# A change to a kernel

A Trainium2 kernel in raw Bass. Each change is traced through the code before it is run; then its result is given, and at the end why.

## The inputs

From the reference program:

~~~python
kernel_name = 'mk_metaformer_d1_conv_nhwc256_r2_c9ecb4'
~~~

The reference program's inputs, by name, type and shape:

~~~text
x: float32 [16, 32, 32, 128]
L0_conv_w1: float32 [1, 1, 128, 32]
L0_conv_b1: float32 [1, 1, 1, 32]
L0_conv_w2: float32 [3, 3, 128, 32]
L0_conv_b2: float32 [1, 1, 1, 32]
L0_conv_w3: float32 [1, 1, 128, 1]
L0_conv_b3: float32 [1, 1, 1, 1]
L0_ffn_W_gat: float32 [128, 16]
L0_ffn_att_src: float32 [4, 4]
L0_ffn_att_dst: float32 [4, 4]
L0_ffn_b_gat: float32 [16]
L0_ffn_ln_gamma: float32 [16]
L0_ffn_ln_beta: float32 [16]
L0_ffn_W1: float32 [4, 128, 256]
L0_ffn_b1: float32 [4, 256]
L0_ffn_W2: float32 [4, 256, 128]
L0_ffn_b2: float32 [4, 128]
L0_ffn_edge_index: int32 [2, 524288]
~~~

## The kernel

This version passes the check below. Parts that the changes do not touch are left out, as marked.

~~~python
from contextlib import ExitStack
from itertools import chain, islice
import concourse.bass as bass
from concourse import mybir
F32, I32, BF16 = mybir.dt.float32, mybir.dt.int32, mybir.dt.bfloat16
ALU, ACT, AX = mybir.AluOpType, mybir.ActivationFunctionType, mybir.AxisListType
P = 128
N_IMG, IMG_H, IMG_W, C = 16, 32, 32, 128
M = N_IMG * IMG_H * IMG_W
E = 524288
HEADS, EXPERTS = 4, 4
HE = HEADS * EXPERTS
HID = 2 * C
GROUPS, IMGS = 4, 4
TILES = IMGS * IMG_H * IMG_W // P
CHUNK = 512
CHUNKS = TILES * P // CHUNK
TPC = CHUNK // P
PADH, PADW = IMG_H + 2, IMG_W + 2
QUAD = 32
TAPS = [(dy, dx) for dy in range(3) for dx in range(3)]
FFN_CHUNKS = M // CHUNK
ROW = E // P
LISTS = 2
LROW = ROW // LISTS
LIST = E // LISTS
SRC_BITS = 14
KEY_BIAS = 512
REAL_END, VALID_END = M, 2 * M
BLOCKS = LROW // P
LEVELS = 7
BANK_T = 4
EVACS = BLOCKS // BANK_T
STRIDE = 64
PIVOTS = LROW // STRIDE
SHARE = 8
SPAN = 3
WINDOW = SPAN * STRIDE
GROUPS_OF_NODES = 2 * P // SHARE
WIN_COLS = 8
WIN_BUFS, PAIR_J = 2, 2
PIV_BATCH = 4
PIV_BATCHES = PIVOTS // PIV_BATCH
WIN_BATCHES = GROUPS_OF_NODES // WIN_COLS
RUN = 64
WIDTH = HEADS + HE
COLS = 8
TRIPS = LROW // (2 * COLS)
PER_TRIP = 2 * COLS * P
MID_TRIPS = 20
EARLY_TRIPS = 31
MIDDLE = EARLY_TRIPS + 1
SPREAD_TRIPS = 33
ALL_TRIPS = MIDDLE + SPREAD_TRIPS
PAY_BLOCKS = LISTS * TRIPS * 2
PAY_ROWS = (PAY_BLOCKS + 2 * ALL_TRIPS) * COLS * P
SLOTS = 24
NODES = 4
NODE_GROUPS = P // NODES
RING = 4
SUPERS = NODE_GROUPS // RING
WIDE = RING * NODES
TERMS = SLOTS + 1
PASSES = LISTS * NODE_GROUPS
NEG = -1e30
STEPS = [(23, 3), (44, 8), (44, 8), (44, 8)]
AHEAD, BETWEEN, AFTER_SWAPS, COUNTING = 12, 1, 1, 2
FIRST_CHUNKS = AHEAD + BETWEEN + AFTER_SWAPS + COUNTING
ROUND_MAGIC = 12582912.0
def trips_before(n):
    return MIDDLE + (SPREAD_TRIPS * (n + 1) >> 5)
def issued_before(n):
    ahead = lambda i: min(ALL_TRIPS, trips_before(i) + 1) if i >= 0 else MIDDLE
    return ahead(n) - ahead(n - 1)
def key_bits_as_float(j):
    import numpy as np
    return float(np.array((j + KEY_BIAS) << SRC_BITS, np.int32).view(np.float32))
def program(nc, x, w1, b1, w2, b2, w3, b3, w_gat, att_src, att_dst, b_gat, ln_gamma, ln_beta,
            ffn_w1, ffn_b1, ffn_w2, ffn_b2, edge_index, out):
    ctx = ExitStack()
    with ctx:
        def sb(name, shape, dt=F32):
            return ctx.enter_context(nc.sbuf_tensor(name, shape, dt))
        def ps(name, shape, dt=F32):
            return ctx.enter_context(nc.psum_tensor(name, shape, dt))
        def sem(name):
            return ctx.enter_context(nc.semaphore(name))
        def bc(ap, axis, shape):
            return ap.unsqueeze(axis).to_broadcast(shape)
        x1_dram = nc.dram_tensor("x1_dram", [M, C], F32).ap()
        node_dram = nc.dram_tensor("node_dram", [M, WIDTH], F32).ap()
        adst_dram = nc.dram_tensor("adst_dram", [M, HEADS], F32).ap()
        keys_dram = [nc.dram_tensor(f"keys_dram{a}", [LIST + WINDOW], F32).ap() for a in range(LISTS)]
        ye_dram = nc.dram_tensor("ye_dram", [FFN_CHUNKS, P, TPC * CHUNK], F32).ap()
        payload = nc.dram_tensor("payload", [PAY_ROWS, WIDTH], F32).ap()
        KA, KB, KC = sb("KA", [P, ROW]), sb("KB", [P, ROW]), sb("KC", [P, ROW])
        XT = sb("XT", [P, M])
        XG = sb("XG", [P, TILES * C])
        ARENA_A = sb("ARENA_A", [P, IMGS * PADH * PADW])
        ARENA_D = sb("ARENA_D", [P, IMGS * PADH * PADW])
        ARENA_Y = sb("ARENA_Y", [P, 4 * CHUNK])
        x_tiles = XG[:, :].rearrange("p (t c) -> p t c", c=C)
        A1 = ARENA_A[:, :].rearrange("p (i a b) -> p i a b", i=IMGS, b=PADW)
        Y = [ARENA_Y[:, i * CHUNK:(i + 1) * CHUNK].rearrange("p (t c) -> p t c", c=C) for i in range(2)]
        YT = [ARENA_Y[:, (2 + i) * CHUNK:(3 + i) * CHUNK] for i in range(2)]
        HH = ARENA_A[:, 0:8 * CHUNK].rearrange("p (m n) -> p m n", n=CHUNK)
        YE = [ARENA_D[:, h * 2048:(h + 1) * 2048].rearrange("p (t n) -> p t n", n=CHUNK) for h in range(2)]
        zeros = XT[:, (GROUPS - 1) * TILES * P:(GROUPS - 1) * TILES * P + P * WIDTH]
        node_rows = XG[:, 0:P * WIDTH].rearrange("p (l f) -> p l f", f=WIDTH)
        def node4(arena, at):
            return arena[:, at:at + P * HEADS].rearrange("p (l g) -> p l g", g=HEADS)
        a_dst, run_max, denom = (node4(XG, P * WIDTH + i * P * HEADS) for i in range(3))
        agg = ARENA_Y[:, 0:P * HE].rearrange("p (l f) -> p l f", f=HE)
        tmp16 = KA[:, 0:P * HE].rearrange("p (l f) -> p l f", f=HE)
        tmp_a, tmp_b = node4(KA, P * HE), node4(KA, P * HE + P * HEADS)
        slot_rows = [k[:, at:at + NODES * TERMS * WIDTH].rearrange("p (c k w) -> p c k w", c=NODES, w=WIDTH)
                     for k, at in ((KA, 0), (KC, 320))]
        tail_x = [XG[:, k * CHUNK:(k + 1) * CHUNK].rearrange("p (t c) -> p t c", c=C) for k in range(RING)]
        ye_in = [XT[:, k * TPC * CHUNK:(k + 1) * TPC * CHUNK] for k in range(RING)]
        work = KB[:, LROW:]
        e_buf = work[:, 0:NODES * TERMS * HEADS]
        exps = e_buf.rearrange("p (c k g) -> p c k g", c=NODES, g=HEADS)
        unused = work[:, 400:400 + NODES * SLOTS].rearrange("p (c k) -> p c k", k=SLOTS)
        g4 = [work[:, 496 + WIDE * i:496 + WIDE * (i + 1)] for i in range(3)]
        den_g, score_g, weight_g, gate_g = (work[:, 544 + 4 * WIDE * i:544 + 4 * WIDE * (i + 1)].rearrange(
            "p (c x) -> p c x", c=WIDE) for i in range(4))
        agg_g, sq_g, greater, equal = (work[:, 800 + HE * WIDE * i:800 + HE * WIDE * (i + 1)].rearrange(
            "p (c f) -> p c f", c=WIDE) for i in range(4))
        starts = ARENA_D[:, 4096:4096 + LISTS * 2 * (P + 1)].rearrange("p (g l) -> p g l", l=P + 1)
        degree = KA[:, 3072:3072 + LISTS * 2 * P].rearrange("p (g l) -> p g l", l=P)
        win_f = KC[:, 320:320 + 2 * P]
        windows = [XG[:, i * WIN_COLS * WINDOW:(i + 1) * WIN_COLS * WINDOW].rearrange("p (c w) -> p c w", w=WINDOW)
                   for i in range(WIN_BUFS)]
        below = KA[:, 0:PAIR_J * WIN_COLS * WINDOW // 2].bitcast(BF16).rearrange(
            "p (j c w) -> p j c w", j=PAIR_J, w=WINDOW)
        hots = [k[:, at:at + PIV_BATCH * 192].bitcast(BF16) for k, at in ((KC, 1216), (XG, 3072))]
        hot_hi = [k[:, 0:PIV_BATCH * 2 * P].rearrange("p (t n) -> p t n", n=2 * P) for k in hots]
        hot_lo = [k[:, PIV_BATCH * 2 * P:].rearrange("p (t n) -> p t n", n=P) for k in hots]
        win_at = KC[:, 832:832 + GROUPS_OF_NODES]
        found = KC[:, 896:896 + WIN_COLS * SHARE].rearrange("p (c j) -> p c j", j=SHARE)
        end_keys = KC[0:1, 1024:1024 + WINDOW]
        ident, ones = sb("ident", [P, P]), sb("ones", [P, P])
        before = sb("before", [P, P])
        signs, part_i = sb("signs", [P, 9]), sb("part_i", [P, 1], I32)
        sign_bits = sb("sign_bits", [P, 8], I32)
        cw1, cw1_blocks = sb("cw1", [P, QUAD]), sb("cw1_blocks", [QUAD, 4, QUAD])
        comp, comp_d = (KC[0:QUAD, i * 1024:i * 1024 + 4 * (P + 4)].rearrange("p (i n) -> p i n", i=4) for i in range(2))
        w3_row, rec_a, rec_b = (KC[:, 2048 + i * P:2048 + (i + 1) * P] for i in range(3))
        E1, e1_bias = sb("E1", [P, P]), sb("e1_bias", [P, 1])
        cw2, cb2 = sb("cw2", [P, 9, QUAD]), sb("cb2", [P, 1])
        w3_col, b3_in = sb("w3_col", [P, 1]), sb("b3_in", [1, P])
        T3, b3_row = sb("T3", [P, P]), sb("b3_row", [1, P])
        node_w = sb("node_w", [P, 2 * HEADS + HE])
        att, att_w = sb("att", [P, 2, HE]), sb("att_w", [P, 2, HE])
        W1, b1c = sb("W1", [P, EXPERTS, HID]), sb("b1c", [P, 8])
        W2, b2r = sb("W2", [P, 8, C]), sb("b2r", [1, EXPERTS * C])
        bn, mean_var = sb("bn", [P, TILES, 6]), sb("mean_var", [P, TILES, 2])
        rstd, rstd1, shift, std = (sb(n, [P, TILES]) for n in ("rstd", "rstd1", "shift", "std"))
        node_out = sb("node_out", [P, TILES, 2 * HEADS + HE])
        key_counts, key_totals = sb("key_counts", [P, 2 * LISTS]), sb("key_totals", [P, 2 * LISTS])
        counts_f, counts_i = sb("counts_f", [1, 8]), sb("counts_i", [1, 8], I32)
        iota_i, iota_f = sb("iota_i", [P, 2 * P], I32), sb("iota_f", [P, 2 * P])
        piv_i, piv_f = sb("piv_i", [P, 3, PIVOTS], I32), sb("piv_f", [P, 2, PIVOTS])
        hist = sb("hist", [P, 2, P])
        counted = hist[:, :, :].rearrange("p g l -> p (g l)")
        cum = KC[:, 576:576 + 2 * P].rearrange("p (g l) -> p g l", l=P)
        hist_tot, hist_off = sb("hist_tot", [P, 2]), sb("hist_off", [P, 2])
        win_i, thresholds = sb("win_i", [P, 2 * P], I32), sb("thresholds", [P, 2 * P])
        last_degree, max_deg = sb("last_degree", [P, P]), sb("max_deg", [P, 1])
        src_buf = [sb(f"src_buf{h}", [P, COLS], I32) for h in range(2)]
        row_buf = [[KC[:, at + h * COLS * WIDTH:at + (h + 1) * COLS * WIDTH].rearrange("p (t f) -> p t f", f=WIDTH)
                    for h in range(2)] for at in (0, 2400, 2720)]
        last_row = sb("last_row", [P, WIDTH])
        slot_iota = sb("slot_iota", [P, SLOTS])
        starts_t, ends_t, degree_t = (sb(n, [P, P]) for n in ("starts_t", "ends_t", "degree_t"))
        starts_x, ends_x = (sb(n, [P, LISTS * P]) for n in ("starts_x", "ends_x"))
        slot_idx = sb("slot_idx", [P, P], I32)
        slot_left = sb("slot_left", [P, NODES])
        extra_idx = sb("extra_idx", [P, NODES], I32)
        short_f, short_i = sb("short_f", [1, NODE_GROUPS]), sb("short_i", [1, NODE_GROUPS], I32)
        lower_i, lower = sb("lower_i", [P, 2, HE], I32), sb("lower", [P, HE])
        gat_par = sb("gat_par", [P, 3, HE])
        beat = sb("beat", [P, P])
        TA = [ps(f"TA{i}", [P, CHUNK]) for i in range(2)]
        MB = [ps(f"MB{i}", [P, CHUNK]) for i in range(2)]
        Z = ps("Z", [P, 2, CHUNK])
        hidden_out = ps("hidden_out", [P, 2, CHUNK])
        PF = [hidden_out[:, i, :] for i in range(2)]
        H = MB[0][:, 0:2 * P].rearrange("p (g l) -> p g l", l=P)
        PO = MB[1]
        def conv_out(i):
            return hidden_out if i % 2 else Z
        names = """weights_in consts edges_in x_in comp_pe comp_dve
            var_ready std_ready norm_ready y_ready xres_ready yt_ready yt_out step1_ready a1_out
            conv_stage rewritten relu_out step3_ready x1_ready node_ready node_out_done node_stored x1_stored
            zeros_stored hid_ready hid_out exp_ready exp_out
            dve_chain counted totals_ready trips_ready
            rows_sorted keys_transposed keys_evacuated keys_stored sources_ready
            hot_ready hist_done hist_tot_ready offsets_ready spread_ready spread_t window_rounds_ready
            starts_ready end_keys_ready end_keys_stored
            boundary_ready max_deg_ready max_deg_t rounds_ready
            extra_idx_ready extra_e_ready extra_e_exp extra_chain
            gpsimd_turns nodes_in init_args init_exps vector_turns sync_turns
            degree_ready starts_turned catch_up_ready slot_idx_ready e_ready e_exp
            score_var score_std logits_ready logits_exp init_done""".split()
        S = {n: sem(n) for n in names}
        extra_gathered = [sem(f"extra_gathered{t}") for t in range(NODES)]
        swap_ready, swapped = ([sem(f"{n}{a}") for a in range(LISTS)] for n in ("swap_ready", "swapped"))
        src_copied, rows_gathered, rows_stored = (
            [[sem(f"{n}{a}{h}") for h in range(2)] for a in range(3)]
            for n in ("src_copied", "rows_gathered", "rows_stored"))
        slots_gathered, slots_used, ye_stored = (
            [sem(f"{n}{h}") for h in range(2)] for n in ("slots_gathered", "slots_used", "ye_stored"))
        tail_in, tail_done, tail_out = ([sem(f"{n}{k}") for k in range(RING)]
                                        for n in ("tail_in", "tail_done", "tail_out"))
        win_in = [[sem(f"win_in{a}{b}") for b in range(WIN_BATCHES)] for a in range(LISTS)]
        win_idx_ready, windows_counted, window_chain = (
            [sem(f"{n}{a}") for a in range(LISTS)] for n in ("win_idx_ready", "windows_counted", "window_chain"))
        block = ctx.enter_context(nc.Block())
        x_groups = x.rearrange("b h w c -> (b h w) c").rearrange("(g t p) c -> g p t c", t=TILES, p=P)
        x1_groups = x1_dram.rearrange("(g t p) c -> g p t c", t=TILES, p=P)
        x1_chunks = x1_dram.rearrange("(s t p) c -> s p t c", t=TPC, p=P)
        out_chunks = out.rearrange("b h w c -> (b h w) c").rearrange("(s t p) c -> s p t c", t=TPC, p=P)
        node_groups = node_dram.rearrange("(g t p) c -> g p t c", t=TILES, p=P)
        adst_groups = adst_dram.rearrange("(g t p) c -> g p t c", t=TILES, p=P)
        listed = payload[0:LISTS * LIST + SLOTS]
        payload_cols = payload.rearrange("(c q t) f -> c q t f", t=COLS, q=P)
        key_windows = [keys.rearrange("(r w) -> r w", w=STRIDE) for keys in keys_dram]
        half = lambda k, a: k[:, a * LROW:(a + 1) * LROW]
        key_cols = [half(KA, a).rearrange("p (c q t) -> p c t q", q=P, t=COLS) for a in range(LISTS)]
        keys_t = [half(KB, a).rearrange("q (p j) -> q j p", j=BLOCKS) for a in range(LISTS)]
        by_head = lambda ap: ap.rearrange("p l (g x) -> p l g x", g=HEADS)
        N_WEIGHTS = 24
        NORMS = GROUPS * 2 * CHUNKS
        def extra_list_trips(eng):
            eng.wait_ge(S["trips_ready"], 1)
            return eng.value_load(counts_i[0:1, 0:1], min_val=1, max_val=TRIPS)
        def extra_list_steps(eng):
            eng.wait_ge(S["rounds_ready"], 1)
            return eng.value_load(counts_i[0:1, 4:5], min_val=1, max_val=PASSES * -(-LIST // SLOTS))
        def catch_up_trips(eng):
            eng.wait_ge(S["catch_up_ready"], 1)
            return eng.value_load(counts_i[0:1, 1:2], min_val=1, max_val=TRIPS)
        def window_rounds(eng, a):
            eng.wait_ge(S["window_rounds_ready"], a + 1)
            return eng.value_load(counts_i[0:1, 2 + a:3 + a], min_val=1, max_val=LIST // WINDOW + 1)
        def swap_quadrants(eng, a, turns=range(3)):
            for n in turns:
                dist = (1, 2, 1)[n]
                eng.wait_ge(swap_ready[a], n + 1)
                for q in range(4):
                    to, frm = QUAD * q, QUAD * (q ^ dist)
                    eng.dma_start(half(KB, a)[to:to + QUAD, :], half(KC if n == 1 else KA, a)[frm:frm + QUAD, :]
                                  ).then_inc(swapped[a], 16)
        def store_keys(eng, a):
            eng.wait_ge(S["rows_sorted"], a + 1)
            eng.dma_start(keys_dram[a][0:LIST].rearrange("(p f) -> p f", p=P), half(KA, a)
                          ).then_inc(S["keys_stored"], 16)
        @block.sync
        def _(sp):
            sp.dma_start(x_tiles, x_groups[0]).then_inc(S["x_in"], 16)
            edge_rows = edge_index.rearrange("a (p f) -> a p f", p=P)
            sp.dma_start(KA[:, :].bitcast(I32), edge_rows[0]).then_inc(S["edges_in"], 16)
            sp.dma_start(KB[:, :].bitcast(I32), edge_rows[1]).then_inc(S["edges_in"], 16)
            loads = [
                (cw1[:, :], w1.rearrange("a b c n -> (a b c) n")),
                (cw1_blocks[:, :, :], w1.rearrange("a b (j k) n -> k (a b j) n", k=QUAD)),
                (comp[:, 0, P:P + 1], b1.rearrange("a b c n -> n (a b c)")),
                (cw2[:, :, :], w2.rearrange("a b c n -> c (a b) n")),
            ] + [(cb2[QUAD * q:QUAD * (q + 1), :], b2.rearrange("a b c n -> n (a b c)")) for q in range(4)] + [
                (w3_row, w3.rearrange("a b c n -> (a b n) c").to_broadcast([P, P])),
                (w3_col[:, :], w3.rearrange("a b c n -> c (a b n)")),
                (b3_in[0:1, 0:1], b3.rearrange("a b c n -> (a b c) n")),
                (node_w[:, HEADS:HEADS + HE], w_gat),
                (att[:, 0, :], att_src.rearrange("a b -> (a b)").unsqueeze(0).to_broadcast([P, HE])),
                (att[:, 1, :], att_dst.rearrange("a b -> (a b)").unsqueeze(0).to_broadcast([P, HE])),
                (W1[:, :, :], ffn_w1.rearrange("e k n -> k e n")),
                (b1c[:, :], ffn_b1.rearrange("e (m p) -> p (e m)", p=P)),
                (W2[:, 0:4, :], ffn_w2[0:2].rearrange("e (k p) n -> p (e k) n", p=P)),
                (W2[:, 4:8, :], ffn_w2[2:4].rearrange("e (k p) n -> p (e k) n", p=P)),
                (b2r[:, 0:2 * C], ffn_b2[0:2].rearrange("e n -> (e n)").unsqueeze(0)),
                (b2r[:, 2 * C:], ffn_b2[2:4].rearrange("e n -> (e n)").unsqueeze(0)),
            ] + [(gat_par[:, i, :], a.unsqueeze(0).to_broadcast([P, HE]))
                 for i, a in enumerate((b_gat, ln_gamma, ln_beta))]
            for dst, src in loads:
                sp.dma_start(dst, src, allow_slow_non_contiguous=True).then_inc(S["weights_in"], 16)
            assert len(loads) == N_WEIGHTS - 1
            sp.wait_ge(S["consts"], 1)
            for a in range(LISTS):
                sp.dma_start(payload[a * LIST:(a + 1) * LIST].rearrange("(a p b) f -> p a (b f)", p=P, b=P),
                             bc(zeros, 1, [P, LIST // (P * P), P * WIDTH])).then_inc(S["zeros_stored"], 16)
            sp.dma_start(payload[LISTS * LIST:LISTS * LIST + SLOTS], zeros[0:SLOTS, 0:WIDTH]).then_inc(S["zeros_stored"], 16)
            for g in range(GROUPS):
                sp.wait_ge(S["x1_ready"], CHUNKS * (g + 1))
                sp.dma_start(x1_groups[g], x_tiles).then_inc(S["x1_stored"], 16)
                sp.wait_ge(S["node_out_done"], CHUNKS * (g + 1))
                sp.dma_start(node_groups[g], node_out[:, :, 0:WIDTH]).then_inc(S["node_stored"], 16)
                sp.dma_start(adst_groups[g], node_out[:, :, WIDTH:]).then_inc(S["node_stored"], 16)
                sp.wait_ge(S["x1_stored"], 16 * (g + 1))
                sp.wait_ge(S["y_ready"], 2 * CHUNKS * (g + 1))
                if g + 1 < GROUPS:
                    sp.dma_start(x_tiles, x_groups[g + 1]).then_inc(S["x_in"], 16)
            sp.wait_ge(S["zeros_stored"], 16 * (LISTS + 1))
            for a in (1, 2):
                for h in range(2):
                    sp.sem_inc(rows_stored[a][h], 16)
            def waited():
                sp.sem_inc(S["sync_turns"], 1)
            def store_rows(trip, beside=0):
                done = trip - (trip >= MIDDLE)
                for h in range(2):
                    sp.wait_ge(rows_gathered[0][h], (done + 1) * (16 * COLS))
                    sp.dma_start(payload_cols[beside + (trip * 2 + h)], row_buf[0][h][:, :, :]).then_inc(rows_stored[0][h], 16)
            def store_more_rows(a, i, first):
                for h in range(2):
                    sp.wait_ge(rows_gathered[a][h], (i + 1) * (16 * COLS))
                    waited()
                    sp.dma_start(payload_cols[((i + first) & (2 * TRIPS - 1)) * 2 + h], row_buf[a][h][:, :, :]
                                 ).then_inc(rows_stored[a][h], 16)
            sp.wait_ge(S["end_keys_ready"], 1)
            for a in range(LISTS):
                sp.dma_start(keys_dram[a][LIST:].unsqueeze(0), end_keys
                             ).then_inc(S["end_keys_stored"], 16)
            store_keys(sp, 0)
            for trip in range(EARLY_TRIPS):
                store_rows(trip)
            with sp.Fori(0, extra_list_trips(sp)) as i:
                store_more_rows(1, i, TRIPS)
            with sp.Fori(0, catch_up_trips(sp)) as i:
                store_more_rows(2, i, EARLY_TRIPS)
            beside = sp.value_load(counts_i[0:1, 5:6], min_val=0, max_val=PAY_BLOCKS)
            trips = iter(range(MIDDLE, ALL_TRIPS))
            for n in range(NODE_GROUPS):
                sg, k = n // RING, n % RING
                for trip in islice(trips, issued_before(n)):
                    store_rows(trip, beside)
                if k == RING - 2:
                    if sg == 0:
                        sp.wait_ge(S["init_done"], 1)
                        sp.wait_ge(S["hid_ready"], 8 * FIRST_CHUNKS)
                    for j in range(RING):
                        if sg:
                            sp.wait_ge(tail_out[j], sg * 16)
                        sp.wait_ge(ye_stored[j % 2], sg * (8 * RING) + 16 * (j // 2 + 1))
                        sp.dma_start(tail_x[j], x1_chunks[sg * RING + j]).then_inc(tail_in[j], 16)
                        sp.dma_start(ye_in[j], ye_dram[sg * RING + j]).then_inc(tail_in[j], 16)
            for h in range(2):
                sp.wait_ge(rows_stored[0][h], (ALL_TRIPS - 1) * 16)
        @block.gpsimd
        def _(pool):
            pool.memset(zeros, 0.0).then_inc(S["consts"], 1)
            pool.memset(ident[:, :], 0.0).then_inc(S["consts"], 1)
            pool.memset(before[:, :], 1.0).then_inc(S["consts"], 1)
            pool.wait_ge(S["consts"], 3)
            pool.affine_select(out=ident[:, :], in_=ident[:, :], compare_op=ALU.not_equal, fill=1.0,
                               base=0, pattern=[[-1, P]], channel_multiplier=1).then_inc(S["consts"], 1)
            pool.affine_select(out=before[:, :], in_=before[:, :], compare_op=ALU.is_gt, fill=0.0,
                               base=0, pattern=[[1, P]], channel_multiplier=-1).then_inc(S["consts"], 1)
            pool.memset(ones[:, :], 1.0).then_inc(S["consts"], 1)
            pool.iota(part_i[:, :], [[0, 1]], 0, 1).then_inc(S["consts"], 1)
            pool.iota(iota_i[:, :], [[1, 2 * P]], 0, 0).then_inc(S["consts"], 1)
            pool.iota(win_i[:, :], [[M, 2], [1, P]], KEY_BIAS, P).then_inc(S["consts"], 1)
            pool.memset(ARENA_A[:, :], 0.0).then_inc(S["consts"], 1)
            swap_quadrants(pool, 0)
            def settled(eng):
                eng.sem_inc(S["gpsimd_turns"], 1)
            def gather_rows(trip):
                done = trip - (trip >= MIDDLE)
                for h in range(2):
                    if done:
                        pool.wait_ge(rows_stored[0][h], done * 16)
                    for t in range(COLS):
                        col = (2 * trip + h) * COLS + t
                        pool.indirect_dma_start(
                            row_buf[0][h][:, t, :], None, node_dram,
                            bass.IndirectOffsetOnAxis(ap=KB[:, col:col + 1].bitcast(I32), axis=0)
                        ).then_inc(rows_gathered[0][h], 16)
            def gather_more_rows(a, i, first):
                for h in range(2):
                    col = pool.snap(((i + first) & (2 * TRIPS - 1)) * (2 * COLS) + h * COLS)
                    pool.wait_ge(rows_stored[a][h], 16 + i * 16)
                    settled(pool)
                    pool.tensor_copy(src_buf[h][:, :], KB[:, bass.ds(col, COLS)].bitcast(I32)
                                     ).then_inc(src_copied[a][h], 1)
                    pool.wait_ge(src_copied[a][h], i + 1)
                    settled(pool)
                    for t in range(COLS):
                        pool.indirect_dma_start(
                            row_buf[a][h][:, t, :], None, node_dram,
                            bass.IndirectOffsetOnAxis(ap=src_buf[h][:, t:t + 1], axis=0)
                        ).then_inc(rows_gathered[a][h], 16)
            def gather_windows(a):
                pool.wait_ge(S["end_keys_stored"], 16 * LISTS)
                pool.wait_ge(S["keys_stored"], 16 * (a + 1))
                with pool.Fori(0, window_rounds(pool, a)) as r:
                    pool.wait_ge(win_idx_ready[a], r + 1)
                    for b in range(WIN_BATCHES):
                        pool.wait_ge(windows_counted[a], r * WIN_BATCHES + b + 1)
                        settled(pool)
                        for k in range(WIN_COLS):
                            col = b * WIN_COLS + k
                            pool.indirect_dma_start(
                                windows[b % WIN_BUFS][:, k, :], None, key_windows[a],
                                bass.IndirectOffsetOnAxis(ap=win_i[:, col:col + 1], axis=0)).then_inc(win_in[a][b], 16)
            pool.wait_ge(S["sources_ready"], 1)
            pool.wait_ge(S["node_stored"], 32 * GROUPS)
            for trip in range(MID_TRIPS):
                gather_rows(trip)
            for a in range(LISTS):
                gather_windows(a)
            for trip in range(MID_TRIPS, EARLY_TRIPS):
                gather_rows(trip)
            pool.wait_ge(S["sources_ready"], 2)
            list_trips = extra_list_trips(pool)
            with pool.Fori(0, list_trips) as i:
                gather_more_rows(1, i, TRIPS)
            for h in range(2):
                pool.wait_ge(rows_gathered[1][h], list_trips * (16 * COLS))
            settled(pool)
            late_trips = catch_up_trips(pool)
            with pool.Fori(0, late_trips) as i:
                gather_more_rows(2, i, EARLY_TRIPS)
            for a, count in ((1, list_trips), (2, late_trips)):
                for h in range(2):
                    pool.wait_ge(rows_stored[a][h], 16 + count * 16)
            settled(pool)
            for h in range(2):
                pool.wait_ge(rows_stored[0][h], EARLY_TRIPS * 16)
            with pool.Fori(0, extra_list_steps(pool)) as i:
                pool.wait_ge(S["extra_idx_ready"], i + 1)
                settled(pool)
                for t in range(NODES):
                    pool.indirect_dma_start(
                        slot_rows[0][:, t, 0:SLOTS, :].rearrange("p k w -> p (k w)"), None, listed,
                        bass.IndirectOffsetOnAxis(ap=extra_idx[:, t:t + 1], axis=0)).then_inc(extra_gathered[t], 16)
            pool.wait_ge(S["slot_idx_ready"], 1)
            trips = iter(range(MIDDLE, ALL_TRIPS))
            for n in range(NODE_GROUPS):
                h = n % 2
                for trip in islice(trips, issued_before(n)):
                    gather_rows(trip)
                for i in range(2):
                    pool.wait_ge(rows_stored[0][i], 16 * (trips_before(n) - 1))
                if n >= 2:
                    pool.wait_ge(slots_used[h], n // 2)
                else:
                    pool.wait_ge(S["init_done"], 1)
                for t in range(NODES):
                    at = n * NODES + t
                    pool.indirect_dma_start(
                        slot_rows[h][:, t, 0:SLOTS, :].rearrange("p k w -> p (k w)"), None, listed,
                        bass.IndirectOffsetOnAxis(ap=slot_idx[:, at:at + 1], axis=0)).then_inc(slots_gathered[h], 16)
        @block.tensor
        def _(pe):
            pe.wait_ge(S["consts"], 10)
            pe.wait_ge(S["weights_in"], 16 * (N_WEIGHTS - 1))
            pe.transpose(TA[0][0:QUAD, 0:P], cw1[:, :], ident[:, :]).then_inc(S["comp_pe"], 1)
            for i in range(3):
                pe.wait_ge(S["comp_dve"], 2 + 2 * i)
                pe.matmul(TA[1][0:QUAD, 0:P + 1], cw1_blocks[:, i, :], comp_d[:, i, 0:P + 1],
                          start=True, stop=True).then_inc(S["comp_pe"], 1)
            pe.wait_ge(S["comp_dve"], 7)
            for i in range(4):
                last = pe.transpose(MB[0][:, QUAD * i:QUAD * (i + 1)], comp[:, i, 0:P], ident[0:QUAD, 0:QUAD])
            last.then_inc(S["comp_pe"], 1)
            pe.wait_ge(S["comp_dve"], 8)
            def norm_step1(g):
                for k in range(CHUNKS + 1):
                    n, j = g * 2 * CHUNKS + k, g * CHUNKS + k - 1
                    if k < CHUNKS:
                        transpose_chunk(n)
                    if k >= 1:
                        pe.wait_ge(S["yt_out"], n)
                        if k >= 3:
                            pe.wait_ge(S["a1_out"], j - 1)
                        elif g:
                            pe.wait_ge(S["node_out_done"], g * CHUNKS)
                        pe.matmul(MB[j % 2][:, :], E1[:, :], YT[(n - 1) % 2], start=True, stop=True
                                  ).then_inc(S["step1_ready"], 1)
            def norm_nodes(g):
                for k in range(CHUNKS + 1):
                    n, j = g * 2 * CHUNKS + CHUNKS + k, g * CHUNKS + k - 1
                    if k < CHUNKS:
                        transpose_chunk(n)
                    if k >= 1:
                        pe.wait_ge(S["yt_out"], n)
                        if k >= 3:
                            pe.wait_ge(S["node_out_done"], j - 1)
                        else:
                            pe.wait_ge(S["x1_ready"], (g + 1) * CHUNKS)
                        for t in range(TPC):
                            tok = (j * TPC + t) * P
                            last = pe.matmul(MB[j % 2][:, t * P:t * P + 2 * HEADS + HE], XT[:, tok:tok + P],
                                             node_w[:, :], start=True, stop=True)
                        last.then_inc(S["node_ready"], 1)
            def transpose_chunk(n):
                pe.wait_ge(S["y_ready"], n + 1)
                if n >= 2:
                    pe.wait_ge(S["yt_out"], n - 1)
                for t in range(TPC):
                    last = pe.transpose(TA[n % 2][:, t * P:(t + 1) * P], Y[n % 2][:, t, :], ident[:, :])
                last.then_inc(S["yt_ready"], 1)
            def convolution(g):
                for i in range(4):
                    if i == 0:
                        pe.wait_ge(S["a1_out"], CHUNKS * (g + 1))
                        if g:
                            pe.wait_ge(S["relu_out"], g * 16 - 4)
                    else:
                        pe.wait_ge(S["rewritten"], g * 12 + 4 * i)
                        if i >= 2:
                            pe.wait_ge(S["relu_out"], g * 16 + 4 * (i - 1))
                        elif g:
                            pe.wait_ge(S["relu_out"], g * 16)
                    for half in range(2):
                        for t, (dy, dx) in enumerate(TAPS):
                            y0 = half * (IMG_H // 2) + dy
                            for q in range(IMGS):
                                last = pe.matmul(conv_out(i)[QUAD * q:QUAD * (q + 1), half, :], cw2[:, t, :],
                                                 A1[:, q, y0:y0 + IMG_H // 2, dx:dx + IMG_W],
                                                 start=t == 0, stop=True, skip_group_check=True)
                    last.then_inc(S["conv_stage"], 1)
            def step3(g):
                pe.wait_ge(S["relu_out"], g * 16 + 16)
                for c in range(CHUNKS):
                    j = g * CHUNKS + c
                    if c >= 2:
                        pe.wait_ge(S["x1_ready"], j - 1)
                    for t in range(TPC):
                        tok = (j * TPC + t) * P
                        pe.matmul(MB[j % 2][:, t * P:(t + 1) * P], XT[:, tok:tok + P], T3[:, :],
                                  start=True, stop=False, skip_group_check=True)
                        last = pe.matmul(MB[j % 2][:, t * P:(t + 1) * P], ones[0:1, :], b3_row[:, :],
                                         start=False, stop=True, skip_group_check=True)
                    last.then_inc(S["step3_ready"], 1)
            for g in range(GROUPS):
                norm_step1(g)
                convolution(g)
                step3(g)
                norm_nodes(g)
            pe.wait_ge(S["counted"], 1)
            pe.wait_ge(S["node_out_done"], CHUNKS * GROUPS)
            pe.matmul(MB[0][:, 0:2 * LISTS], ones[:, :], key_counts[:, :], start=True, stop=True
                      ).then_inc(S["totals_ready"], 1)
            def experts(n):
                for m in range(8):
                    pe.wait_ge(S["hid_out"], n * 8 + m + 1)
                    pe.matmul(PF[m % 2][:, :], W1[:, m // 2, (m % 2) * P:(m % 2) * P + P],
                              XT[:, n * CHUNK:(n + 1) * CHUNK], start=True, stop=True).then_inc(S["hid_ready"], 1)
                pe.wait_ge(S["hid_out"], n * 8 + 10)
# ... lines 551 to 559 left out
            for a in range(LISTS):
                pe.wait_ge(S["rows_sorted"], a + 1)
                for n in range(a * EVACS, (a + 1) * EVACS):
                    if n >= 2:
                        pe.wait_ge(S["keys_evacuated"], n - 1)
                    for q in range(BANK_T):
                        j = BANK_T * n + q
                        last = pe.transpose(TA[n % 2][:, q * P:(q + 1) * P], key_cols[j // BLOCKS][:, (j % BLOCKS) // COLS, j % COLS, :], ident[:, :])
                    last.then_inc(S["keys_transposed"], 1)
                if a == 0:
# ... lines 570 to 605 left out
        def _(act):
            act.wait_ge(S["consts"], 10)
            def norm_chunk(n, k):
                if n >= 2:
                    act.wait_ge(S["yt_ready"], n - 1)
                for t in range(TPC):
                    tt = TPC * k + t
                    last = act.activation(Y[n % 2][:, t, :], x_tiles[:, tt, :], ACT.Identity,
                                          scale=rstd[:, tt:tt + 1], bias=shift[:, tt:tt + 1])
                last.then_inc(S["y_ready"], 1)
# ... lines 616 to 659 left out
            def roots(n):
                act.wait_ge(S["var_ready"], n + 1)
                act.activation(std[:, :], std[:, :], ACT.Sqrt).then_inc(S["std_ready"], 1)
# ... lines 663 to 682 left out
            def hidden(n):
                for m in range(8):
                    act.wait_ge(S["hid_ready"], n * 8 + m + 1)
                    act.activation(HH[:, m, :], PF[m % 2][:, :], ACT.Gelu, bias=b1c[:, m:m + 1]
                                   ).then_inc(S["hid_out"], 1)
            def outputs(n):
                if n >= 2:
                    act.wait_ge(ye_stored[n % 2], 16 * (n // 2))
                for t in range(TPC):
                    act.wait_ge(S["exp_ready"], n * TPC + t + 1)
                    act.activation(YE[n % 2][:, t, :], Z[:, t % 2, :], ACT.Copy).then_inc(S["exp_out"], 1)
                act.wait_ge(S["exp_out"], 2 + (n + 1) * TPC)
                act.dma_start(ye_dram[n], YE[n % 2].rearrange("p t n -> p (t n)")).then_inc(ye_stored[n % 2], 16)
            def evacuate_keys(a):
                for n in range(a * EVACS, (a + 1) * EVACS):
                    act.wait_ge(S["keys_transposed"], n + 1)
                    k = BANK_T * (n % EVACS)
                    act.activation(keys_t[a][:, k:k + BANK_T, :], TA[n % 2][:, :].rearrange("p (q c) -> p q c", c=P),
                                   ACT.Copy).then_inc(S["keys_evacuated"], 1)
            chunks = iter(range(FFN_CHUNKS))
            def feed_forward(count):
                for n in islice(chunks, count):
                    hidden(n)
                    outputs(n)
# ... lines 707 to 720 left out
            act.dma_start(a_dst, adst_dram.rearrange("(l p) f -> p l f", p=P)).then_inc(S["nodes_in"], 16)
            act.dma_start(last_row[:, :], node_dram[M - 1:M, :].to_broadcast([P, WIDTH])).then_inc(S["nodes_in"], 16)
            act.wait_ge(S["init_args"], 1)
            act.activation(tmp_a, tmp_a, ACT.Exp)
# ... lines 725 to 728 left out
            def store_results(sg):
                for k in range(RING):
                    act.wait_ge(tail_done[k], sg + 1)
                    act.dma_start(out_chunks[sg * RING + k], tail_x[k]).then_inc(tail_out[k], 16)
            def attention(n):
                act.wait_ge(S["e_ready"], n + 1)
                act.activation(e_buf, e_buf, ACT.Exp).then_inc(S["e_exp"], 1)
# ... lines 736 to 755 left out
        def _(dve):
            links = [0]
            def link(ins):
                links[0] += 1
                ins.then_inc(S["dve_chain"], 1)
                dve.wait_ge(S["dve_chain"], links[0])
# ... lines 762 to 764 left out
            def normalise(n, eps):
                for t in range(TILES):
                    last = dve.bn_aggr(mean_var[:, t, :], bn[:, t, :])
                link(last)
                ts(std[:, :], mean_var[:, :, 1], eps, None, ALU.add).then_inc(S["var_ready"], 1)
                dve.wait_ge(S["std_ready"], n + 1)
                link(dve.reciprocal(rstd[:, :], std[:, :]))
                link(ts(rstd1[:, :], rstd[:, :], 1.0, None, ALU.add))
                link(tt(shift[:, :], mean_var[:, :, 0], rstd[:, :], ALU.mult))
                ts(shift[:, :], shift[:, :], -1.0, None, ALU.mult).then_inc(S["norm_ready"], 1)
            def token_stats(g):
                dve.wait_ge(S["x_in"], 16 * (g + 1))
                for t in range(TILES):
                    last = dve.bn_stats(bn[:, t, :], x_tiles[:, t, :])
                link(last)
                if g:
                    dve.wait_ge(S["y_ready"], 2 * CHUNKS * g)
                normalise(2 * g, 1e-6)
# ... lines 783 to 812 left out
            def make_keys():
                A, B, Cc = KA[:, :], KB[:, :], KC[:, :]
                Ai, Bi, Ci = A.bitcast(I32), B.bitcast(I32), Cc.bitcast(I32)
                for m in range(8):
# ... lines 817 to 833 left out
            def totals():
                dve.wait_ge(S["totals_ready"], 1)
                link(cp(key_totals[:, :], MB[0][:, 0:2 * LISTS]))
                n = counts_f[0:1, 0:1]
                link(ts(n, key_totals[0:1, 2:3], 1.0 / PER_TRIP, 0.5 - 0.5 / PER_TRIP, ALU.mult, ALU.add))
                link(ts(n, n, ROUND_MAGIC, None, ALU.add))
                link(ts(n, n, -ROUND_MAGIC, 1.0, ALU.add, ALU.max))
                cp(counts_i[0:1, 0:1], n).then_inc(S["trips_ready"], 1)
            def exchange(src, dst, run, stride, n=LROW):
                if 2 * run <= n:
                    def part(b, d, h):
                        return b.rearrange("p (b d g h j) -> p b d g h j", d=2, g=run // (2 * stride), h=2,
                                           j=stride)[:, :, d, :, h, :]
                    turns = (0, 1)
                else:
                    def part(b, d, h):
                        return b.rearrange("p (g h j) -> p g h j", h=2, j=stride)[:, :, h, :]
# ... lines 851 to 855 left out
            def split_keys():
                a, b = KA[:, :], KC[:, :]
                run = 2
                while run <= RUN:
# ... lines 860 to 877 left out
            def row_steps(keys, other):
                a, b = keys, other
                stride = LROW // 2
                while stride:
                    exchange(a, b, 2 * LROW, stride)
                    a, b = b, a
                    stride //= 2
                    yield
            def quadrant_step(which, keys, frm, copy):
                swaps[which] += 1
                dve.sem_inc(swap_ready[which], 1)
                yield
                dve.wait_ge(swapped[which], 64 * swaps[which])
                link(stt(keys, copy, -1.0, frm, ALU.mult, ALU.min))
            def sort_keys(which):
                keys, copy, other = (half(k, which) for k in (KA, KB, KC))
                def times_sign(col, frm=keys):
                    link(ts(keys, frm, signs[:, col:col + 1], None, ALU.mult))
                a, b = keys, other
                run = RUN
                while run < LROW:
                    stride = run // 2
                    while stride:
# ... lines 901 to 907 left out
                for m in range(1, LEVELS + 1):
# ... lines 909 to 923 left out
                    for s in range(min(m, 5) - 1, -1, -1):
                        exchange(a, b, (1 << m) if m < 5 else LROW, 1 << s)
                        a, b = b, a
                        yield
# ... lines 928 to 938 left out
            def sort_steps(n, a=0):
                for _ in range(n):
                    next(sorting[a], None)
# ... lines 942 to 944 left out
            for g in range(GROUPS):
# ... lines 946 to 948 left out
                for c in range(CHUNKS):
                    j = g * CHUNKS + c
                    dve.wait_ge(S["step3_ready"], j + 1)
                    dve.wait_ge(S["xres_ready"], j + 1)
                    flat = XG[:, c * CHUNK:(c + 1) * CHUNK]
                    tt(flat, flat, MB[j % 2][:, :], ALU.add).then_inc(S["x1_ready"], 1)
                    dve.wait_ge(S["x1_ready"], j + 1)
# ... lines 956 to 965 left out
            def sources(a):
                dve.wait_ge(S["keys_evacuated"], (a + 1) * EVACS)
                k = half(KB, a).bitcast(I32)
                ts(k, k, (1 << SRC_BITS) - 1, None, ALU.bitwise_and).then_inc(S["sources_ready"], 1)
            def find_starts(a):
# ... lines 971 to 1010 left out
                link(dve.memset(counted, 0.0))
                dve.sem_inc(windows_counted[a], WIN_BUFS)
                WINDOW_OPS = WIN_BATCHES * (2 * SHARE // PAIR_J + 1) + 2
                with dve.Fori(0, window_rounds(dve, a)) as r:
                    done = [0]
                    def window_link(ins):
                        done[0] += 1
                        ins.then_inc(window_chain[a], 1)
                        dve.wait_ge(window_chain[a], r * WINDOW_OPS + done[0])
                    for b in range(WIN_BATCHES):
                        dve.wait_ge(win_in[a][b], (r + 1) * (16 * WIN_COLS))
                        cols = slice(WIN_COLS * SHARE * b, WIN_COLS * SHARE * (b + 1))
                        shape = [P, PAIR_J, WIN_COLS, WINDOW]
                        for j in range(0, SHARE, PAIR_J):
                            limits = shared(thresholds[:, cols])[:, :, j:j + PAIR_J].rearrange("p c j -> p j c")
                            window_link(tt(below, bc(windows[b % WIN_BUFS], 1, shape), bc(limits, 3, shape), ALU.is_lt))
                            window_link(red(found[:, :, j:j + PAIR_J].rearrange("p c j -> p j c"), below, AX.X, ALU.add))
                        dve.sem_inc(windows_counted[a], 1)
                        window_link(tt(shared(counted[:, cols]), shared(counted[:, cols]), found, ALU.add))
# ... lines 1030 to 1120 left out
            def waits_done():
                dve.sem_inc(S["vector_turns"], 1)
            by_slot = [P, NODES, SLOTS, HEADS]
            split = lambda ap: ap.rearrange("p c k (g x) -> p (c k) g x", g=HEADS)
            def scores(rows, cols, then, settle=lambda: None):
                e = exps[:, :, 0:SLOTS, :]
                ts(exps[:, :, SLOTS, :], run_max[:, cols, :], 0.0, None, ALU.add)
                ts(rows[:, :, SLOTS, HEADS:], agg[:, cols, :], 0.0, None, ALU.add)
                then(tt(e, rows[:, :, 0:SLOTS, 0:HEADS], bc(a_dst[:, cols, :], 2, by_slot), ALU.add))
                then(stt(e, e, 0.2, e, ALU.mult, ALU.max))
                then(stt(e, bc(unused, 3, by_slot), NEG, e, ALU.mult, ALU.add))
                settle()
                then(red(run_max[:, cols, :], exps.rearrange("p c k g -> p c g k"), AX.X, ALU.max))
                return tt(exps, exps, bc(run_max[:, cols, :], 2, [P, NODES, TERMS, HEADS]), ALU.subtract)
            def sums(rows, cols, then, settle=lambda: None):
                so_far = exps[:, :, SLOTS, :]
                then(tt(split(rows[:, :, :, HEADS:]), split(rows[:, :, :, HEADS:]),
                        bc(exps.rearrange("p c k g -> p (c k) g"), 3, [P, NODES * TERMS, HEADS, EXPERTS]), ALU.mult))
                then(tt(so_far, so_far, denom[:, cols, :], ALU.mult))
                settle()
                red(denom[:, cols, :], exps.rearrange("p c k g -> p c g k"), AX.X, ALU.add)
                return red(agg[:, cols, :], rows[:, :, :, HEADS:].rearrange("p c k f -> p c f k"), AX.X, ALU.add)
            EXTRA_OPS = 10
            with dve.Fori(0, extra_list_steps(dve)) as i:
                done = [0]
                def extra_link(ins):
                    done[0] += 1
                    ins.then_inc(S["extra_chain"], 1)
                    dve.wait_ge(S["extra_chain"], i * EXTRA_OPS + done[0])
# ... lines 1150 to 1223 left out
_INS = ['x', 'L0_conv_w1', 'L0_conv_b1', 'L0_conv_w2', 'L0_conv_b2', 'L0_conv_w3', 'L0_conv_b3', 'L0_ffn_W_gat',
        'L0_ffn_att_src', 'L0_ffn_att_dst', 'L0_ffn_b_gat', 'L0_ffn_ln_gamma', 'L0_ffn_ln_beta', 'L0_ffn_W1',
        'L0_ffn_b1', 'L0_ffn_W2', 'L0_ffn_b2', 'L0_ffn_edge_index']
def kernel(**inputs):
# ... lines 1228 to 1233 left out
    for name in _INS:
        a = _np.ascontiguousarray(inputs[name])
        arrays[f"in_{name}_dram"] = a
        args.append(nc.dram_tensor(f"in_{name}_dram", a.shape, _mybir.dt.from_np(a.dtype), kind="ExternalInput").ap())
    out = nc.dram_tensor("out_dram", (16, 32, 32, 128), _mybir.dt.float32, kind="ExternalOutput").ap()
# ... lines 1239 to 1242 left out
~~~

## The check

Each version is built for the chip and then run in the instruction-level simulator with its race detector on. The run must end, and the outputs must be finite and agree with the reference within bounds. A version can fail by a data race, a semaphore race, a deadlock, NaN or inf, wrong values, a read of memory that it has not written, or a refusal by the build. The simulator fills memory that was never written with NaN and refuses most reads of bytes that still belong to an earlier tile. The race detector takes semaphore waits and drains, with what follows from them, as order. Queue order serves between TensorE's matmuls and transposes, except in the row-tile case below; on another engine it does not order a compute instruction's write after an earlier compute instruction's read, whatever the distance. It also counts as data races, when nothing orders them, two engines on one PSUM bank and 32-partition quadrant, reads included; two matmuls from different row tiles of one tiling mode into one bank and quadrant; and two Pool instructions in which different Q7 cores both read or both write the same 16 partitions, the cores being counted from each operand's start partition. A wait on an engine's compute instruction covers its earlier compute instructions. Most reads of SBUF or PSUM bytes last written under another tensor's name are refused, padding included.

## Change 1, to the kernel above

~~~diff
--- before.py
+++ after.py
@@ -38,7 +38,7 @@
 WINDOW = SPAN * STRIDE
 GROUPS_OF_NODES = 2 * P // SHARE
 WIN_COLS = 8
-WIN_BUFS, PAIR_J = 2, 2
+WIN_BUFS, PAIR_J = 4, 2
 PIV_BATCH = 4
 PIV_BATCHES = PIVOTS // PIV_BATCH
 WIN_BATCHES = GROUPS_OF_NODES // WIN_COLS
@@ -47,7 +47,8 @@
 COLS = 8
 TRIPS = LROW // (2 * COLS)
 PER_TRIP = 2 * COLS * P
-MID_TRIPS = 20
+FIRST_TRIPS = 20
+MID_TRIPS = 27
 EARLY_TRIPS = 31
 MIDDLE = EARLY_TRIPS + 1
 SPREAD_TRIPS = 33
@@ -129,8 +130,8 @@
         starts = ARENA_D[:, 4096:4096 + LISTS * 2 * (P + 1)].rearrange("p (g l) -> p g l", l=P + 1)
         degree = KA[:, 3072:3072 + LISTS * 2 * P].rearrange("p (g l) -> p g l", l=P)
         win_f = KC[:, 320:320 + 2 * P]
-        windows = [XG[:, i * WIN_COLS * WINDOW:(i + 1) * WIN_COLS * WINDOW].rearrange("p (c w) -> p c w", w=WINDOW)
-                   for i in range(WIN_BUFS)]
+        windows = [k[:, at:at + WIN_COLS * WINDOW].rearrange("p (c w) -> p c w", w=WINDOW)
+                   for k, at in ((XG, 0), (XG, WIN_COLS * WINDOW), (ARENA_Y, 0), (KC, LROW))]
         below = KA[:, 0:PAIR_J * WIN_COLS * WINDOW // 2].bitcast(BF16).rearrange(
             "p (j c w) -> p j c w", j=PAIR_J, w=WINDOW)
         hots = [k[:, at:at + PIV_BATCH * 192].bitcast(BF16) for k, at in ((KC, 1216), (XG, 3072))]
@@ -168,8 +169,8 @@
         win_i, thresholds = sb("win_i", [P, 2 * P], I32), sb("thresholds", [P, 2 * P])
         last_degree, max_deg = sb("last_degree", [P, P]), sb("max_deg", [P, 1])
         src_buf = [sb(f"src_buf{h}", [P, COLS], I32) for h in range(2)]
-        row_buf = [[KC[:, at + h * COLS * WIDTH:at + (h + 1) * COLS * WIDTH].rearrange("p (t f) -> p t f", f=WIDTH)
-                    for h in range(2)] for at in (0, 2400, 2720)]
+        row_buf = [[k[:, at + h * COLS * WIDTH:at + (h + 1) * COLS * WIDTH].rearrange("p (t f) -> p t f", f=WIDTH)
+                    for h in range(2)] for k, at in ((KC, 0), (KC, 3584), (ARENA_A, 4096))]
         last_row = sb("last_row", [P, WIDTH])
         slot_iota = sb("slot_iota", [P, SLOTS])
         starts_t, ends_t, degree_t = (sb(n, [P, P]) for n in ("starts_t", "ends_t", "degree_t"))
@@ -404,10 +405,12 @@
                                 bass.IndirectOffsetOnAxis(ap=win_i[:, col:col + 1], axis=0)).then_inc(win_in[a][b], 16)
             pool.wait_ge(S["sources_ready"], 1)
             pool.wait_ge(S["node_stored"], 32 * GROUPS)
-            for trip in range(MID_TRIPS):
+            for trip in range(FIRST_TRIPS):
                 gather_rows(trip)
-            for a in range(LISTS):
-                gather_windows(a)
+            gather_windows(0)
+            for trip in range(FIRST_TRIPS, MID_TRIPS):
+                gather_rows(trip)
+            gather_windows(1)
             for trip in range(MID_TRIPS, EARLY_TRIPS):
                 gather_rows(trip)
             pool.wait_ge(S["sources_ready"], 2)
~~~

### Trace

1. The hunks in order.
- `WIN_BUFS` goes from 2 to 4. It sets `b % WIN_BUFS` on Pool and DVE, and `dve.sem_inc(windows_counted[a], WIN_BUFS)`.
- `FIRST_TRIPS = 20` is new, and `MID_TRIPS` goes from 20 to 27.
- `windows` becomes four views: XG 0, XG 1536, ARENA_Y 0 and KC 2048 (LROW).
- `row_buf` keeps set 0 at KC 0. Set 1 moves from KC 2400 to KC 3584, and set 2 from KC 2720 to ARENA_A 4096.
- On Pool, seven `gather_rows` trips (20 to 26) now lie between `gather_windows(0)` and `gather_windows(1)`. Four trips (27 to 30) remain after them.

2. Sizes. ROW = 524288/128 = 4096, so KC has 4096 columns and LROW = 2048. `WIN_COLS * WINDOW` = 8·192 = 1536.
- XG has 32·128 = 4096 columns. Its windows take 0..1536 and 1536..3072, and the second `hots` takes 3072..3840.
- ARENA_Y has 2048 columns and its window takes 0..1536.
- The KC window takes 2048..3584.
- `COLS * WIDTH` = 160, so row set 1 takes KC 3584..3904. Set 2 takes ARENA_A 4096..4416, inside 4·34·34 = 4624.
All views are in bounds. No `sb` tensor was added, so space does not change.

3. Does the four-deep ring let a buffer be overwritten while it is read? WIN_BATCHES = 32/8 = 4. Pool waits `windows_counted[a]` for `r * WIN_BATCHES + b + 1`.
- Round 0 asks for 1, 2, 3, 4. The initial increment of 4 meets all of them.
- Round 1, batch 0 asks for 5. That is the first `dve.sem_inc(windows_counted[a], 1)`, issued after batch 0's last `window_link`, whose wait covers the `tt(below, ...)` reads of buffer 0.
- Round 1, batch 3 asks for 8, the fourth such increment, for buffer 3. Round 2, batch 1 asks for 10, which is round 1's batch 1.
With four batches and four buffers, `b % 4` equals b on both sides. The ring closes.

4. Can a completion count be met by the wrong DMAs? `win_in[a][b]` has its own semaphore per batch, and DVE waits `(r + 1) * (16 * WIN_COLS)`, 128 in round 0. Batch b of round 1 is issued only after that batch was counted in round 0, hence after its 128 was observed. The Trainium skill warns, on its DMA page, that two in-flight DMAs sharing a semaphore can fill each other's count. Here the eight DMAs of a batch are all awaited together, and the next round cannot overlap them.

5. Can `win_i` change under an index read? Pool waits `win_idx_ready[a]` for r + 1 each round. DVE has awaited all four `win_in[a][b]` by the end of a round, so the gathers have finished before the rest of the round body can form new indices. The code that writes `win_i` is in left-out lines, but a deeper ring does not let Pool pass the index wait.

6. Who else touches ARENA_Y 0..1536?
- `Y` and `YT` belong to the norms. Pool waits `node_stored` for `32 * GROUPS` before any trip. Those stores follow `node_out_done` at 32, which follows the PE work that used Y and YT.
- `agg` covers all of ARENA_Y. Its printed uses are in `scores` and `sums`, later on DVE. Its initialisation draws on `node_rows`, XG 0..2560, which already overlaps the old windows, so it must come after the counting in the passing version too.
The new Pool writes therefore sit between two ordered uses.

7. Who else touches KC 2048..3584? Early users include `comp`, `comp_d` and the three rows at 2048..2432, all during setup. `slot_rows[1]` covers 320..2320 and is gathered only after `init_done`. Old row sets 1 and 2, at 2400..3040, have moved out. The serious user is `half(KC, 1)`, the alternate buffer of `sort_keys(1)`.

8. Could list 1 still be in its sort when `gather_windows(0)` writes KC 2048? Pool's first window waits for `window_rounds_ready` 1, `win_idx_ready[0]` 1 and `windows_counted[0]` 1. All come from `find_starts(0)` on DVE, the engine that also runs `sort_keys(1)`. If the DVE program finishes both sorts before `find_starts(0)`, those waits order the gather after the last DVE exchange. A swap DMA reading `half(KC, 1)` would also be done, because DVE waits `swapped[which]`.
If `find_starts(0)` precedes the end of sort 1, the gather would overwrite keys. The call order lies in lines 1030 to 1120, left out. Of the scratch of `find_starts`, `win_f`, `cum`, `win_at`, `found` and `hots` do stay in KC 0..2048 or in XG, which fits either order. No printed line shows an overlap.

9. Row set 1 at KC 3584..3904: the same half of KC as before, no printed view crosses it, and the window ends exactly at 3584. `gather_more_rows(1, ...)` waits for `sources_ready` 2 and comes after both `gather_windows` calls.

10. Row set 2 at ARENA_A 4096..4416: `HH = ARENA_A[:, 0:8 * CHUNK]` ends at 4096, so the feed-forward running beside it does not overlap. `A1` was last read by the convolutions, before the node outputs that Pool awaited. The writer is the indirect DMA. SP reads only after `rows_gathered[2][h]` reaches `(i + 1) * 128`, and Pool reuses the buffer after `rows_stored[2][h]`.

11. The reordered trips. Pool still issues 0 to 30 in ascending order: 20, then 7, then 4. `gather_rows` waits `rows_stored[0][h]` for `done * 16`, and SP's loop over `EARLY_TRIPS` runs in the same order. SP reaches that loop after `end_keys_ready` and `store_keys(sp, 0)`, neither of which needs list 1's windows. Trip 26 reads KB columns up to 431, inside half 0, made valid by `sources_ready` 1. Row set 0 stays at KC 0..320, below `win_f` at 320, so find_starts(1) beside these trips meets no printed view. No wait cycle appears.

12. Turn counts: `settled(pool)` appears per window batch and in `gather_more_rows`, not in `gather_rows`. The number and order of `gpsimd_turns` increments is therefore unchanged.

13. Operand legality: the DVE reads of the windows all start at partition 0 in SBUF in float32, and the window gathers write SBUF rows of 192 contiguous words. Nothing new touches PSUM.

14. Weighing: ring, semaphores, row buffers and trip order all close. The riskiest access is the window at KC 2048. DVE's own order plus `windows_counted` closes it if both sorts precede `find_starts(0)`. If not, a data race would be met first. The forecast leans to a pass.

Verdict before the run: it passes the check (chance of passing: 68 in 100).

### Result

The version passed the check. It also gave the right result on a Trainium2 chip.

## Why change 1 passed

A near version failed with a data race:

~~~text
RaceCondition: Single-core race (core 0)
READ(KC) without proper synchronization with prior op WRITE(KC) that updates rows_gathered10 to 16, but this READ only waited on rows_gathered10 >= 0. The prior op is SDMA packets on SWDGE queue 0 (qPoolDynamic) engines 0,1,2,3,4,5,6,7,8,9,10,11,12,13,14,15 (#572 on engine 0).
Prior Instruction I-2889 :  PL DMACopy out=[dt.float32@KC_set+2400:[[4096, 128], [1, 20]]] in=[dt.float32@node_dram_set:[[20, 16384], [1, 20]], dt.int32@src_buf0_set:[[8, 128], [1, 1]], R[Pool_last_index_2887]] queue=qPoolDynamic mode=Copy oob_is_err=True cce_op=AluOpType.bypass single_packet=False ant_dge_precooked=False  update:S[rows_gathered10]+=16
[cut]
~~~

From that version to this one:

~~~diff
--- before.py
+++ after.py
@@ -170,6 +170,6 @@
         last_degree, max_deg = sb("last_degree", [P, P]), sb("max_deg", [P, 1])
         src_buf = [sb(f"src_buf{h}", [P, COLS], I32) for h in range(2)]
-        row_buf = [[KC[:, at + h * COLS * WIDTH:at + (h + 1) * COLS * WIDTH].rearrange("p (t f) -> p t f", f=WIDTH)
-                    for h in range(2)] for at in (0, 2400, 2720)]
+        row_buf = [[k[:, at + h * COLS * WIDTH:at + (h + 1) * COLS * WIDTH].rearrange("p (t f) -> p t f", f=WIDTH)
+                    for h in range(2)] for k, at in ((KC, 0), (KC, 3584), (ARENA_A, 4096))]
         last_row = sb("last_row", [P, WIDTH])
         slot_iota = sb("slot_iota", [P, SLOTS])
~~~

The easiest place to break is KC. The fourth window, `(KC, LROW)`, takes columns 2048 to 3583. With the old bases `(0, 2400, 2720)`, row sets 1 and 2 lie at 2400 to 2719 and 2720 to 3039, inside that window. The new `row_buf` puts set 1 at KC 3584 to 3903, just past the window's end, and set 2 at ARENA_A 4096 to 4415, past `HH`, which ends at 4096.

The near version kept the old bases. Its message names the earlier operation: an indirect copy writing `KC_set+2400`, 20 columns wide, indexed by `src_buf0`, updating `rows_gathered10`. That is row set 1, half 0. The reader's instruction is cut off; likely it is DVE's `tt(below, ...)` reading the KC window, which waits on `win_in[a][b]` and never on `rows_gathered[1]`, matching ">= 0". Pool issues those row gathers after `gather_windows(1)`, and no printed wait between the two names `windows_counted`.

Here disjoint columns remove the need for that order. The message asks for an order between a read and a DMA write that share bytes; with the old bases the useful order would have been for the row gather to wait until the last window had been read. Within the ring, `windows_counted` asks 5 before round 1 refills buffer 0. The version also gave the right result on a chip.

The trace in hindsight. The forecast was right. Steps 2, 7, 9 and 10 decided it: window end 3584, set 1 from 3584, set 2 from 4096. Step 7 saw that the old sets "have moved out" but did not say that staying would race. Step 9 is false in "no printed view crosses it": `half(KC, 1)` spans KC 2048 to 4095, so it contains 3584 to 3903. Step 7 is also false in listing `comp` and `comp_d` among the users of KC 2048 to 3583: they take KC 0 to 527 and 1024 to 1551, and only the three rows lie in the new range. Step 3 is false in placing the increment after batch 0's last `window_link`: one more, the add into `counted`, follows it; the increment does come after the last read of the window, so the ring still closes. Step 6's "`agg` covers all of ARENA_Y" is exact, since P·HE = 128·16 = 2048. Steps 5 and 8 rested on left-out lines (the `win_i` writer, the order of `sort_keys(1)` and `find_starts(0)`); step 14's doubt about that order is settled for the checker by the pass, and the chip result agrees.

To carry over. When a buffer ring grows into a shared arena, list every view whose columns fall in the new range, and check that later DMA writers of those columns either wait for the ring's last readers or have been moved clear.
